# A change to a kernel

A Trainium2 kernel in Tile for eight cores. Each change is traced through the code before it is run; then its result is given, and at the end why.

## The inputs

From the reference program:

~~~python
kernel_name = 'mk_adj_resnorm_d2_adj_r2_a3da42'
~~~

The reference program's inputs, by name, type and shape, before any split over the cores:

~~~text
x: bfloat16 [4096, 64]
adj: bfloat16 [4096, 4096]
L0_gnn_W_gat: bfloat16 [64, 64]
L0_gnn_a_gat: bfloat16 [128, 1]
L0_gnn_w_ih_e: bfloat16 [192, 128]
L0_gnn_w_hh_e: bfloat16 [192, 64]
L0_gnn_b_ih_e: bfloat16 [192]
L0_gnn_b_hh_e: bfloat16 [192]
L0_gnn_w_ih_n: bfloat16 [192, 64]
L0_gnn_w_hh_n: bfloat16 [192, 64]
L0_gnn_b_ih_n: bfloat16 [192]
L0_gnn_b_hh_n: bfloat16 [192]
L1_gnn_t: bfloat16 [1]
~~~

## The kernel

This version passes the check below. Lines that stand in the diff are not repeated here, as marked.

~~~python
# ... lines 1 to 3 stand in the diff
BF = mybir.dt.bfloat16
F32 = mybir.dt.float32
ALU = mybir.AluOpType
ACT = mybir.ActivationFunctionType
NEG = 9000000000000000.0
# ... lines 9 to 247 stand in the diff
~~~

## The check

Each version is built for the chip and then run in the instruction-level simulator with its race detector on. The run must end, and the outputs must be finite and agree with the reference within bounds. A version can fail by a data race, a semaphore race, a deadlock, NaN or inf, wrong values, a read of memory that it has not written, or a refusal by the build. The simulator fills memory that was never written with NaN and refuses most reads of bytes that still belong to an earlier tile. Tile gives a tile its slot at its first write; tiles of one tag take their slots in the order in which the code first writes them, while other ready work may be reordered; a deadlock over slots is found when the kernel is built.

## Change 1, to the kernel above

~~~diff
--- before.py
+++ after.py
@@ -1,3 +1,4 @@
+import contextlib
 import concourse.bass as bass
 from concourse import mybir
 from concourse.masks import make_identity
@@ -9,239 +10,430 @@
 EPS = 1e-5
 NT = 4
 GROUPS = [list(range(8))]
+CHUNKS = {0: [(0, 8), (8, 16), (16, 24), (24, 32)], 1: [(0, 16), (16, 32)],
+          2: [(0, 16), (16, 32)], 3: [(0, 16), (16, 24), (24, 32)]}
+RELU_DVE = {(2, 1), (3, 0), (3, 1), (3, 2)}
 def input_shard_spec():
     return {"adj": (("core_a", "core_b", "hbm"), None)}
+class Op:
+    def __init__(self, eng, dur, due, deps, fn, take=None, give=None):
+        self.eng, self.dur, self.due, self.deps, self.fn = eng, dur, due, deps, fn
+        self.take, self.give, self.start, self.end = take, give, None, None
+class Graph:
+    def __init__(self):
+        self.ops = []
+    def add(self, eng, dur, due, deps, fn, **kw):
+        op = Op(eng, dur, due, [d for d in deps if d is not None], fn, **kw)
+        self.ops.append(op)
+        return op
+    def landed(self, at):
+        op = Op(None, 0, 0, [], None)
+        op.start, op.end = at, at
+        return op
+    def order(self, slots):
+        free, left, done = {}, list(self.ops), []
+        while left:
+            best = None
+            for i, op in enumerate(left):
+                if any(d.end is None for d in op.deps):
+                    continue
+                if op.take and slots[op.take] == 0:
+                    continue
+                at = free.get(op.eng, 0.0)
+                for d in op.deps:
+                    at = max(at, d.end + (0.0 if d.eng is None else 0.2 if d.eng == "PE" and op.eng != "PE" else 0.13))
+                key = (at, op.due, i)
+                if best is None or key < best[0]:
+                    best = (key, i, at)
+            _, i, at = best
+            op = left.pop(i)
+            op.start, op.end = at, at + op.dur
+            free[op.eng] = op.end
+            if op.take:
+                slots[op.take] -= 1
+            if op.give:
+                slots[op.give] += 1
+            done.append(op)
+        return sorted(done, key=lambda o: o.start)
 def kernel(tc, ins, outs):
     nc = tc.nc
     adj, x = ins["adj"], ins["x"]
     out = outs[0]
-    pid_g = nc.gpsimd.partition_id()
-    with (
-        tc.sbuf_pool(name="const", bufs=1) as cp,
-        tc.sbuf_pool(name="work", bufs=2) as wp,
-        tc.sbuf_pool(name="fn", bufs=3) as fp,
-        tc.psum_pool(name="pacc", bufs=2) as pap,
-        tc.psum_pool(name="pgate", bufs=2) as pgp,
-        tc.psum_pool(name="ptr", bufs=2) as ptp,
-        tc.psum_pool(name="pset", bufs=2) as psp,
-    ):
-        idb = cp.tile([128, 128], BF, name="idb")
+    E = mybir.EngineType
+    with contextlib.ExitStack() as stack:
+        cp = stack.enter_context(tc.sbuf_pool(name="const", bufs=1))
+        bp = stack.enter_context(tc.psum_pool(name="bank", bufs=1))
+        tp = stack.enter_context(tc.psum_pool(name="tr", bufs=2))
+        stack.enter_context(tc.manual_schedule(engines={E.PE, E.DVE, E.Activation, E.SP, E.Pool}))
+        def sb(name, shape, dt=F32):
+            return cp.tile(shape, dt, name=name)
+        aT = [sb(f"aT{t}", [128, 32, 128], BF) for t in range(NT)]
+        xq = sb("xq", [128, 32, 66], BF)
+        x_v = x[:, :].rearrange("(k p) f -> p k f", p=128)
+        wieT = sb("wieT", [128, 1, 192], BF)
+        for k0 in range(0, 32, 8):
+            nc.scalar.dma_start(out=xq[:, k0:k0 + 8, 0:64], in_=x_v[:, k0:k0 + 8, :])
+        for t in range(NT):
+            for c, (k0, k1) in enumerate(CHUNKS[t]):
+                nc.sync.dma_start_transpose(out=aT[t][:, k0:k1, :],
+                                            in_=adj[128 * t:128 * (t + 1), 128 * k0:128 * k1])
+                if (t, c) == (1, 0):
+                    nc.sync.dma_start_transpose(out=wieT[:], in_=ins["L0_gnn_w_ih_e"][:, :])
+        pid = nc.gpsimd.partition_id()
+        db = sb("db", [128, 4], BF)
+        nc.gpsimd.dma_start(out=db[:], in_=adj[:, :].flatten()[bass.ds(pid * 512, 512, 4097)]
+                            .rearrange("(t p) -> p t", p=128))
+        xo = sb("xo", [128, 4, 65], BF)
+        nc.gpsimd.dma_start(out=xo[:, :, 0:64],
+                            in_=x[bass.ds(pid * 512, 512), :].rearrange("(t p) f -> p t f", t=4))
+        idb = sb("idb", [128, 128], BF)
         make_identity(nc, idb[:])
-        nidb = cp.tile([128, 128], BF, name="nidb")
-        xq = cp.tile([128, 32, 66], BF, name="xq")
-        nc.gpsimd.memset(xq[:, :, 64:65], 1.0)
-        aT = [cp.tile([128, 32, 128], BF, name=f"aT{t}") for t in range(NT)]
-        x_v = x[:, :].rearrange("(k p) f -> p k f", p=128)
-        wieT = cp.tile([128, 1, 192], BF, name="wieT")
-        def load_a(t, k0, k1):
-            nc.sync.dma_start_transpose(out=aT[t][:, k0:k1, :],
-                                        in_=adj[128 * t:128 * (t + 1), 128 * k0:128 * k1])
-        def load_x(k0, k1):
-            nc.scalar.dma_start(out=xq[:, k0:k1, 0:64], in_=x_v[:, k0:k1, :])
-        for k0 in range(0, 32, 8):
-            load_a(0, k0, k0 + 8)
-            load_x(k0, k0 + 8)
-        load_a(1, 0, 16)
-        nc.sync.dma_start_transpose(out=wieT[:], in_=ins["L0_gnn_w_ih_e"][:, :])
-        load_a(1, 16, 32)
-        for t in range(2, NT):
-            load_a(t, 0, 16)
-            load_a(t, 16, 32)
-        x_own = cp.tile([128, 4, 64], BF, name="x_own")
-        nc.gpsimd.dma_start(out=x_own[:],
-                            in_=x[bass.ds(pid_g * 512, 512), :].rearrange("(t p) f -> p t f", t=4))
-        wnat = cp.tile([96, 3, 2, 64], BF, name="wnat")
+        wnat = sb("wnat", [96, 3, 2, 64], BF)
         for n, key in enumerate(("w_hh_e", "w_hh_n", "w_ih_n")):
-            nc.scalar.dma_start(out=wnat[:, n], in_=ins["L0_gnn_" + key][:, :].rearrange("(c p) f -> p c f", p=96))
-        wg = cp.tile([64, 64], BF, name="wg")
-        av = cp.tile([64, 2], BF, name="av")
-        nc.scalar.dma_start(out=wg[:], in_=ins["L0_gnn_W_gat"][:, :])
-        nc.scalar.dma_start(out=av[:], in_=ins["L0_gnn_a_gat"][:, :].rearrange("(c p) o -> p (c o)", p=64))
-        wh = cp.tile([66, 512], BF, name="wh")
-        nc.gpsimd.memset(wh[:], 0.0)
+            nc.gpsimd.dma_start(out=wnat[:, n], in_=ins["L0_gnn_" + key][:, :].rearrange("(c p) f -> p c f", p=96))
+        wg = sb("wg", [64, 64], BF)
+        av = sb("av", [64, 2], BF)
+        nc.gpsimd.dma_start(out=wg[:], in_=ins["L0_gnn_W_gat"][:, :])
+        nc.gpsimd.dma_start(out=av[:], in_=ins["L0_gnn_a_gat"][:, :].rearrange("(c p) o -> p (c o)", p=64))
+        wh = sb("wh", [66, 512], BF)
+        xT = sb("xT", [66, 4, 128], BF)
+        nhalf = sb("nhalf", [128, 1])
+        warm = sb("warm", [128, 128], BF)
+        wgT = sb("wgT", [64, 65], BF)
+        nc.vector.memset(warm[:], 0.0)
+        nc.vector.memset(xq[:, :, 64:65], 1.0)
+        nc.vector.memset(xo[:, :, 64:65], 1.0)
+        nc.vector.memset(wh[:], 0.0)
+        nc.vector.memset(xT[64:66, :, :], 1.0)
+        nc.vector.memset(nhalf[:], -0.5)
+        nc.vector.memset(wgT[:], 0.0)
         bias = {k: ins["L0_gnn_" + k][:].rearrange("(o f) -> o f", o=1)
                 for k in ("b_ih_e", "b_hh_e", "b_ih_n", "b_hh_n")}
-        nc.scalar.dma_start(out=wh[64:65, 0:192], in_=bias["b_ih_e"])
-        nc.scalar.dma_start(out=wh[64:65, 192:384], in_=bias["b_ih_n"])
-        nc.scalar.dma_start(out=wh[65:66, 0:128], in_=bias["b_hh_e"][:, 0:128])
-        nc.scalar.dma_start(out=wh[65:66, 192:320], in_=bias["b_hh_n"][:, 0:128])
-        nc.scalar.dma_start(out=wh[65:66, 384:448], in_=bias["b_hh_e"][:, 128:192])
-        nc.scalar.dma_start(out=wh[65:66, 448:512], in_=bias["b_hh_n"][:, 128:192])
-        nc.vector.tensor_scalar(nidb[:], idb[:], -1.0, None, ALU.mult)
-        nhalf = cp.tile([128, 1], F32, name="nhalf")
-        nc.gpsimd.memset(nhalf[:], -0.5)
-        xT = cp.tile([66, 4, 128], BF, name="xT")
-        nc.gpsimd.memset(xT[64:66, :, :], 1.0)
-        xo1 = cp.tile([128, 4, 65], BF, name="xo1")
-        xo2 = cp.tile([128, 4, 65], BF, name="xo2")
-        nc.gpsimd.memset(xo1[:, :, 64:65], 1.0)
-        nc.gpsimd.memset(xo2[:, :, 64:65], -1.0)
-        nc.gpsimd.tensor_copy(xo1[:, :, 0:64], x_own[:])
-        nc.gpsimd.tensor_copy(xo2[:, :, 0:64], x_own[:])
-        mine = cp.tile([128, 4, 64], BF, name="mine")
-        every = cp.tile([128, 4, 8, 64], BF, name="every")
-        wc = cp.tile([64, 192], BF, name="wc")
-        uu = cp.tile([128, 195], F32, name="uu")
-        def setup():
-            pw = psp.tile([64, 3, 2, 96], BF, name="pw")
+        nc.gpsimd.dma_start(out=wh[64:65, 0:192], in_=bias["b_ih_e"])
+        nc.gpsimd.dma_start(out=wh[64:65, 192:384], in_=bias["b_ih_n"])
+        nc.gpsimd.dma_start(out=wh[65:66, 0:128], in_=bias["b_hh_e"][:, 0:128])
+        nc.gpsimd.dma_start(out=wh[65:66, 192:320], in_=bias["b_hh_n"][:, 0:128])
+        nc.gpsimd.dma_start(out=wh[65:66, 384:448], in_=bias["b_hh_e"][:, 128:192])
+        nc.gpsimd.dma_start(out=wh[65:66, 448:512], in_=bias["b_hh_n"][:, 128:192])
+        tl = sb("tl", [128, 1])
+        nc.scalar.activation(tl[:], nhalf[:], ACT.Tanh)
+        B = [bp.tile([128, 512], F32, name=f"B{i}") for i in range(6)]
+        for i in range(26):
+            nc.tensor.matmul(B[5][:, 0:128], warm[:], warm[:], start=(i == 0), stop=(i == 25),
+                             skip_group_check=True)
+        g = Graph()
+        V, S, P, G = "DVE", "ACT", "PE", "POOL"
+        def dv(n, mode=1, ptr=0):
+            return (66 + n / mode) / 960 + 0.061 * ptr
+        def ac(n, psum=True):
+            return (n + (60 if psum else 112)) / 1200
+        def pe(n):
+            return n / 1950 + 0.01
+        l_d, l_x, l_w, l_b = (g.landed(v) for v in (12.0, 12.8, 15.0, 20.5))
+        df = sb("df", [128, 4])
+        dh = sb("dh", [128, 4])
+        cf = sb("cf", [128, 4, 4])
+        xcb = sb("xcb", [128, 4, 2, 65], BF)
+        xcf = sb("xcf", [128, 4, 2, 64])
+        idf = sb("idf", [128, 128])
+        o_df = g.add(V, dv(4), 12, [l_d], lambda: nc.vector.tensor_copy(df[:], db[:]))
+        o_c = [g.add(V, dv(4), 12, [l_d], fn) for fn in (
+            lambda: nc.vector.tensor_scalar(cf[:, :, 0], db[:], 0.0, -1.0, ALU.is_gt, ALU.mult),
+            lambda: nc.vector.tensor_scalar(cf[:, :, 1], db[:], 0.0, -1.0, ALU.is_lt, ALU.mult),
+            lambda: nc.vector.tensor_scalar(cf[:, :, 2], db[:], -1.0, 0.0, ALU.mult, ALU.min),
+            lambda: nc.vector.tensor_scalar(cf[:, :, 3], db[:], -1.0, None, ALU.mult),
+        )]
+        o_dh = g.add(V, dv(4), 28, [l_d], lambda: nc.vector.tensor_scalar(dh[:], db[:], 0.5, None, ALU.mult))
+        o_idf = g.add(V, dv(128), 13, [], lambda: nc.vector.tensor_copy(idf[:], idb[:]))
+        o_xcb = g.add(V, dv(520), 13, [l_x] + o_c, lambda: nc.vector.tensor_tensor(
+            xcb[:], xo[:].unsqueeze(2).to_broadcast([128, 4, 2, 65]),
+            cf[:, :, 0:2].unsqueeze(3).to_broadcast([128, 4, 2, 65]), ALU.mult))
+        o_xcf = g.add(V, dv(512), 13, [l_x] + o_c, lambda: nc.vector.tensor_tensor(
+            xcf[:], xo[:, :, 0:64].unsqueeze(2).to_broadcast([128, 4, 2, 64]),
+            cf[:, :, 2:4].unsqueeze(3).to_broadcast([128, 4, 2, 64]), ALU.mult))
+        winT = sb("winT", [64, 192], BF)
+        wc = sb("wc", [64, 192], BF)
+        uu = sb("uu", [128, 195])
+        nab = sb("nab", [64, 2, 128], BF)
+        pt = {}
+        def tr(key, shape, dt=BF):
+            pt[key] = tp.tile(shape, dt, name="tr")
+            return pt[key]
+        def f_w():
+            pw = tr("w", [64, 3, 2, 96])
             for n in range(3):
                 for c in range(2):
                     nc.tensor.transpose(pw[:, n, c, :], wnat[:, n, c, :], idb[0:96, 0:96])
-            pw3 = pw[:].rearrange("p n c f -> p n (c f)")
-            nc.vector.tensor_copy(wh[0:64, 0:384].rearrange("p (n f) -> p n f", n=2)[:, :, 0:128], pw3[:, 0:2, 0:128])
-            nc.vector.tensor_copy(wh[0:64, 384:512].rearrange("p (n f) -> p n f", n=2), pw3[:, 0:2, 128:192])
-            winT = cp.tile([64, 192], BF, name="winT")
-            nc.vector.tensor_copy(winT[:], pw3[:, 2, :])
-            px = psp.tile([64, 5, 128], BF, name="pw")
+        o_w = g.add(P, pe(576), 15, [l_w], f_w, take="tr")
+        def pw3():
+            return pt["w"][:].rearrange("p n c f -> p n (c f)")
+        o_wh = [g.add(S, ac(256), 16, [o_w], lambda: nc.scalar.copy(
+                    wh[0:64, 0:384].rearrange("p (n f) -> p n f", n=2)[:, :, 0:128], pw3()[:, 0:2, 0:128])),
+                g.add(S, ac(128), 16, [o_w], lambda: nc.scalar.copy(
+                    wh[0:64, 384:512].rearrange("p (n f) -> p n f", n=2), pw3()[:, 0:2, 128:192]))]
+        o_winT = g.add(S, ac(192), 16, [o_w] + o_wh, lambda: nc.scalar.copy(winT[:], pw3()[:, 2, :]), give="tr")
+        def f_x():
+            px = tr("x", [64, 5, 128])
             for s in range(4):
-                nc.tensor.transpose(px[:, s, :], x_own[:, s, :], idb[:])
+                nc.tensor.transpose(px[:, s, :], xo[:, s, 0:64], idb[:])
             nc.tensor.transpose(px[:, 4, 0:64], wg[:], idb[0:64, 0:64])
-            nc.vector.tensor_copy(xT[0:64, :, :], px[:, 0:4, :])
-            wgT = cp.tile([64, 65], BF, name="wgT")
-            nc.gpsimd.memset(wgT[:], 0.0)
-            nc.vector.tensor_copy(wgT[:, 0:64], px[:, 4, 0:64])
-            pc = psp.tile([128, 512], F32, name="pw")
-            nc.tensor.matmul(pc[0:64, 0:192], wgT[:, 0:64], winT[:], start=True, stop=True)
-            nc.vector.tensor_copy(wc[:], pc[0:64, 0:192])
-            nab = cp.tile([64, 2, 128], BF, name="nab")
-            nc.vector.tensor_scalar(nab[:], av[:].unsqueeze(2).to_broadcast([64, 2, 128]), -1.0, None, ALU.mult)
-            pu = psp.tile([128, 512], F32, name="pw")
+        o_x = g.add(P, pe(576), 15, [l_x, l_w], f_x, take="tr")
+        o_xT = g.add(S, ac(512), 16, [o_x], lambda: nc.scalar.copy(xT[0:64, :, :], pt["x"][:, 0:4, :]))
+        o_wgT = g.add(S, ac(64), 16, [o_x, o_xT], lambda: nc.scalar.copy(wgT[:, 0:64], pt["x"][:, 4, 0:64]), give="tr")
+        o_pc = g.add(P, pe(192), 17, [o_wgT, o_winT], lambda: nc.tensor.matmul(
+            tr("c", [64, 192], F32)[:], wgT[:, 0:64], winT[:], start=True, stop=True), take="tr")
+        o_wc = g.add(S, ac(192), 17, [o_pc], lambda: nc.scalar.copy(wc[:], pt["c"][:]), give="tr")
+        o_nab = g.add(V, dv(256), 16, [l_w], lambda: nc.vector.tensor_scalar(
+            nab[:], av[:].unsqueeze(2).to_broadcast([64, 2, 128]), -1.0, None, ALU.mult))
+        def f_u():
+            pu = tr("u", [128, 195], F32)
             for s in range(3):
                 nc.tensor.matmul(pu[:, 65 * s:65 * (s + 1)], nab[:, s % 2, :], wgT[:], start=True, stop=True,
                                  skip_group_check=True)
-            nc.vector.tensor_copy(uu[:], pu[:, 0:195])
+        o_u = g.add(P, pe(195), 17, [o_wgT, o_nab], f_u, take="tr")
+        o_uu = g.add(S, ac(195), 17, [o_u], lambda: nc.scalar.copy(uu[:], pt["u"][:]), give="tr")
         LO = (0, 65, 130, 194)
         WD = (65, 65, 64, 64)
-        def stream(t):
-            acc = pap.tile([128, 260], F32, name="acc")
-            a = aT[t]
-            first = True
-            for u in range(2):
-                ks = slice(16 * u, 16 * u + 16)
-                mp = fp.tile([128, 16, 128], BF, name="mp")
-                mn = fp.tile([128, 16, 128], BF, name="mn")
-                rl = fp.tile([128, 16, 128], BF, name="rl")
-                nh = 2 if t == 0 else 1
-                for h in range(nh):
-                    w = 16 // nh
-                    o = slice(w * h, w * h + w)
-                    i = slice(16 * u + w * h, 16 * u + w * h + w)
-                    nc.vector.tensor_scalar(mp[:, o, :], a[:, i, :], 0.0, None, ALU.is_gt)
-                    nc.vector.tensor_scalar(mn[:, o, :], a[:, i, :], 0.0, None, ALU.is_lt)
-                    nc.scalar.activation(rl[:, o, :], a[:, i, :], ACT.Relu)
-                for k in range(16):
-                    for f, src in enumerate((mp, mn, rl, a)):
-                        kk = 16 * u + k if f == 3 else k
-                        nc.tensor.matmul(acc[:, LO[f]:LO[f] + WD[f]], src[:, kk, :], xq[:, 16 * u + k, 0:WD[f]],
-                                         start=first, stop=False, skip_group_check=True)
-                        first = False
-            nf = fp.tile([128, 4, 128], BF, name="nf")
-            nc.gpsimd.tensor_tensor(nf[:, 3, :], a[:, bass.ds(pid_g * 4 + t, 1), :].rearrange("p k i -> p (k i)"),
-                                    nidb[:], ALU.mult)
-            nc.gpsimd.tensor_scalar(nf[:, 0, :], nf[:, 3, :], 0.0, -1.0, ALU.is_lt, ALU.mult)
-            nc.gpsimd.tensor_scalar(nf[:, 1, :], nf[:, 3, :], 0.0, -1.0, ALU.is_gt, ALU.mult)
-            nc.gpsimd.tensor_scalar(nf[:, 2, :], nf[:, 3, :], 0.0, None, ALU.min)
-            for f in range(4):
-                w = WD[f] if f < 3 else 65
-                nc.tensor.matmul(acc[:, LO[f]:LO[f] + w], nf[:, f, :], (xo1 if f < 3 else xo2)[:, t, 0:w],
-                                 start=False, stop=(f == 3), skip_group_check=True)
-            return acc
-        def tail(t, acc):
-            pg = pgp.tile([128, 512], F32, name="pg")
-            nc.tensor.matmul(pg[:], xT[:, t, :], wh[:], start=True, stop=False, skip_group_check=True)
-            pn = acc[:, 0:130].rearrange("p (c f) -> p c f", c=2)
+        bank = {0: (0, 0, 0, 0), 1: (1, 1, 1, 1), 2: (2, 2, 2, 2), 3: (0, 0, 1, 4)}
+        pgb = {0: 3, 1: 4, 2: 5, 3: 3}
+        acc_free = {}
+        def acc(t, f):
+            return B[bank[t][f]][:, LO[f]:LO[f] + WD[f]]
+        land = {}
+        at = {0: (11.8, 14.3, 15.3, 16.3), 1: (18.3, 20.4), 2: (22.3, 24.3), 3: (26.3, 27.4, 28.6)}
+        for t in range(NT):
+            for c in range(len(CHUNKS[t])):
+                land[t, c] = g.landed(at[t][c])
+        x_land = [g.landed(v) for v in (12.0, 13.0, 13.7, 14.4)]
+        clock = [12.5]
+        fn = {}
+        main = {}
+        def masks(t, c):
+            k0, k1 = CHUNKS[t][c]
+            n = (k1 - k0) * 128
+            for f, nm in enumerate(("mp", "mn", "rl")):
+                fn[f, t, c] = sb(f"{nm}{t}_{c}", [128, k1 - k0, 128], BF)
+            src = aT[t][:, k0:k1, :]
+            due = clock[0] - 1.5
+            fn["mp", t, c] = g.add(V, dv(n, 4), due, [land[t, c]], lambda: nc.vector.tensor_scalar(
+                fn[0, t, c][:], src, 0.0, None, ALU.is_gt))
+            fn["mn", t, c] = g.add(V, dv(n, 4), due, [land[t, c]], lambda: nc.vector.tensor_scalar(
+                fn[1, t, c][:], src, 0.0, None, ALU.is_lt))
+            if (t, c) in RELU_DVE:
+                fn["rl", t, c] = g.add(V, dv(n, 4), due + 0.3, [land[t, c]], lambda: nc.vector.tensor_scalar(
+                    fn[2, t, c][:], src, 0.0, None, ALU.max))
+            else:
+                fn["rl", t, c] = g.add(S, ac(n, False), due - 0.5, [land[t, c]], lambda: nc.scalar.activation(
+                    fn[2, t, c][:], src, ACT.Relu))
+        def products(t, c, f, first):
+            k0, k1 = CHUNKS[t][c]
+            dep = [land[t, c]] if f == 3 else [fn[("mp", "mn", "rl")[f], t, c]]
+            for h in range(k0, k1, 8):
+                def go(h=h):
+                    for k in range(h, h + 8):
+                        lhsT = aT[t][:, k, :] if f == 3 else fn[f, t, c][:, k - k0, :]
+                        nc.tensor.matmul(acc(t, f), lhsT, xq[:, k, 0:WD[f]], start=False, stop=False,
+                                         skip_group_check=True)
+                main.setdefault((t, f), []).append(
+                    g.add(P, pe(8 * WD[f]), clock[0], dep + [x_land[h // 8], first[f]], go))
+                clock[0] += pe(8 * WD[f])
+        def corrections(t, deps):
+            w = (E.PE,)
+            b = bank[t]
+            def go_b():
+                nc.tensor.matmul(B[b[0]][:, 0:130], idb[:], xcb[:, t].rearrange("p c f -> p (c f)"),
+                                 start=True, stop=False, skip_group_check=True)
+            pb = g.add(P, pe(130), clock[0], [o_xcb] + deps[b[0]], go_b)
+            if b[2] == b[3]:
+                def go_f():
+                    nc.tensor.matmul(B[b[2]][:, 130:258], idf[:], xcf[:, t].rearrange("p c f -> p (c f)"),
+                                     start=False, stop=False, skip_group_check=True)
+                pf = g.add(P, pe(512), clock[0], [o_xcf, o_idf, pb], go_f)
+                return [pb, pb, pf, pf]
+            pr = []
+            for f in (2, 3):
+                def go_1(f=f):
+                    nc.tensor.matmul(acc(t, f), idf[:], xcf[:, t, f - 2, :], start=True, stop=False,
+                                     skip_group_check=True)
+                pr.append(g.add(P, pe(256), clock[0], [o_xcf, o_idf] + deps[b[f]], go_1))
+            return [pb, pb] + pr
+        mine = sb("mine", [128, 4, 64], BF)
+        every = sb("every", [128, 4, 8, 64], BF)
+        def tail(t, end, readers):
+            last = t == NT - 1
+            w = {}
+            def W(name, shape, dt=F32):
+                w[name] = sb(f"{name}{t}", shape, dt)
+                return w[name]
+            pg = B[pgb[t]]
+            pn = B[bank[t][0]][:, 0:130].rearrange("p (c f) -> p c f", c=2)
+            accP = B[bank[t][0]][:, 0:130]
             cnt = pn[:, :, 64]
-            s_b = wp.tile([128, 2, 64], BF, name="s_b")
-            nc.scalar.copy(s_b[:], pn[:, :, 0:64])
-            pst = ptp.tile([128, 128], BF, name="pst")
-            nc.tensor.transpose(pst[:], s_b[:].rearrange("p c f -> p (c f)"), idb[:])
-            sT = wp.tile([128, 128], BF, name="sT")
-            nc.scalar.copy(sT[:], pst[:])
-            nc.tensor.matmul(pg[:, 0:192], sT[:], wieT[:, 0, :], start=False, stop=False, skip_group_check=True)
-            fe = wp.tile([128, 2], F32, name="fe")
-            jk = wp.tile([128, 130], F32, name="jk")
+            x_t = xo[:, t, 0:64]
+            A = {}
+            def op(name, eng, dur, before, deps, fnc, **kw):
+                A[name] = g.add(eng, dur, end - before, [A.get(d, None) if isinstance(d, str) else d for d in deps],
+                                fnc, **kw)
+            PN = main[t, 0] + main[t, 1]
+            RA = main[t, 2] + main[t, 3]
+            if not last:
+                PN = PN + RA
+            op("pgx", P, pe(512), 6.5, [o_xT, l_b, l_w] + o_wh + readers.get(pgb[t], []), lambda: nc.tensor.matmul(
+                pg[:], xT[:, t, :], wh[:], start=True, stop=False, skip_group_check=True))
+            s_b = W("s_b", [128, 2, 64], BF)
+            op("s_b", S, ac(128), 6.5, PN, lambda: nc.scalar.copy(s_b[:], pn[:, :, 0:64]))
+            sT = W("sT", [128, 128], BF)
+            op("T1", P, pe(128), 6.2, ["s_b"], lambda: nc.tensor.transpose(
+                tr(("s", t), [128, 128])[:], s_b[:].rearrange("p c f -> p (c f)"), idb[:]), take="tr")
+            op("sT", S, ac(128), 6.0, ["T1"], lambda: nc.scalar.copy(sT[:], pt["s", t][:]), give="tr")
+            op("gs", P, pe(192), 5.8, ["sT", "pgx"], lambda: nc.tensor.matmul(
+                pg[:, 0:192], sT[:], wieT[:, 0, :], start=False, stop=False, skip_group_check=True))
+            fe = W("fe", [128, 2])
+            jk = [W(f"jk{c}_", [128, 130]) for c in range(2)]
             for c in range(2):
-                nc.vector.scalar_tensor_tensor(jk[:], acc[:, 0:130], 1.0, uu[:, 65 * c:65 * c + 130],
-                                               ALU.mult, ALU.mult, accum_out=fe[:, c:c + 1])
-            ng = wp.tile([128, 2], F32, name="ng")
-            nc.vector.tensor_scalar(ng[:], cnt, 0.0, NEG, ALU.is_le, ALU.mult)
-            fl2 = wp.tile([128, 2], F32, name="fl2")
-            nc.vector.scalar_tensor_tensor(fl2[:], fe[:], 0.2, fe[:], ALU.mult, ALU.min)
-            fk = wp.tile([128, 2], F32, name="fk")
-            nc.vector.tensor_tensor(fk[:], fl2[:], ng[:], ALU.add)
-            mx = wp.tile([128, 1], F32, name="mx")
-            nc.vector.scalar_tensor_tensor(mx[:], fk[:, 0:1], NEG, fk[:, 1:2], ALU.min, ALU.min)
-            ex = wp.tile([128, 3], F32, name="ex")
-            nc.scalar.activation(ex[:, 1:3], fk[:], ACT.Exp, bias=mx[:], scale=-1.0)
-            den = wp.tile([128, 1], F32, name="den")
-            jk2 = wp.tile([128, 2], F32, name="jk2")
-            nc.vector.scalar_tensor_tensor(jk2[:], cnt, 1.0, ex[:, 1:3], ALU.max, ALU.mult, accum_out=den[:])
-            nc.vector.tensor_tensor(ex[:, 0:1], ex[:, 1:2], ex[:, 2:3], ALU.subtract)
-            ri = wp.tile([128, 1], F32, name="ri")
-            nc.vector.reciprocal(ri[:], den[:])
-            ww = wp.tile([128, 3], F32, name="ww")
-            nc.vector.tensor_scalar(ww[:], ex[:], ri[:], None, ALU.mult)
-            g1 = wp.tile([128, 64], F32, name="g1")
-            nc.vector.tensor_scalar(g1[:], acc[:, 130:194], ww[:, 0:1], None, ALU.mult)
-            gb = wp.tile([128, 64], BF, name="gb")
-            nc.vector.scalar_tensor_tensor(gb[:], acc[:, 194:258], ww[:, 2:3], g1[:], ALU.mult, ALU.add)
-            dv = wp.tile([128, 1], F32, name="dv")
-            nc.vector.tensor_copy(dv[:], acc[:, 258:259])
-            pgt = ptp.tile([64, 128], BF, name="pst")
-            nc.tensor.transpose(pgt[:], gb[:], idb[:])
-            gT = wp.tile([64, 128], BF, name="gT")
-            nc.scalar.copy(gT[:], pgt[:])
-            nc.tensor.matmul(pg[:, 192:384], gT[:], wc[:], start=False, stop=True, skip_group_check=True)
+                op(f"f{c}", V, dv(130), 6.6, PN + [o_uu], lambda c=c: nc.vector.scalar_tensor_tensor(
+                    jk[c][:], accP, 1.0, uu[:, 65 * c:65 * c + 130], ALU.mult, ALU.mult, accum_out=fe[:, c:c + 1]))
+            ng, fl2, fk = W("ng", [128, 2]), W("fl2", [128, 2]), W("fk", [128, 2])
+            op("ng", V, dv(2), 6.4, PN, lambda: nc.vector.tensor_scalar(ng[:], cnt, 0.0, NEG, ALU.is_le, ALU.mult))
+            op("fl2", V, dv(2), 6.2, ["f0", "f1"], lambda: nc.vector.scalar_tensor_tensor(
+                fl2[:], fe[:], 0.2, fe[:], ALU.mult, ALU.min))
+            op("fk", V, dv(2), 6.0, ["fl2", "ng"], lambda: nc.vector.tensor_tensor(fk[:], fl2[:], ng[:], ALU.add))
+            mx = W("mx", [128, 1])
+            op("mx", V, dv(2), 5.8, ["fk"], lambda: nc.vector.scalar_tensor_tensor(
+                mx[:], fk[:, 0:1], NEG, fk[:, 1:2], ALU.min, ALU.min))
+            ex = W("ex", [128, 3])
+            op("ex", S, ac(2), 5.6, ["mx"], lambda: nc.scalar.activation(
+                ex[:, 1:3], fk[:], ACT.Exp, bias=mx[:], scale=-1.0))
+            den, jk2, ri, ww = W("den", [128, 1]), W("jk2", [128, 2]), W("ri", [128, 1]), W("ww", [128, 3])
+            op("den", V, dv(2), 5.3, ["ex"], lambda: nc.vector.scalar_tensor_tensor(
+                jk2[:], cnt, 1.0, ex[:, 1:3], ALU.max, ALU.mult, accum_out=den[:]))
+            op("exd", V, dv(2), 5.3, ["ex"], lambda: nc.vector.tensor_tensor(
+                ex[:, 0:1], ex[:, 1:2], ex[:, 2:3], ALU.subtract))
+            op("ri", V, dv(1), 5.1, ["den"], lambda: nc.vector.reciprocal(ri[:], den[:]))
+            op("ww", V, dv(3, 1, 1), 4.9, ["ri", "exd"], lambda: nc.vector.tensor_scalar(
+                ww[:], ex[:], ri[:], None, ALU.mult))
+            g1, gb = W("g1", [128, 64]), W("gb", [128, 64], BF)
+            op("g1", S, ac(64), 4.7, ["ww"] + main[t, 2], lambda: nc.scalar.activation(
+                g1[:], acc(t, 2), ACT.Copy, scale=ww[:, 0:1]))
+            op("gb", V, dv(64, 1, 1), 4.5, ["g1"] + main[t, 3], lambda: nc.vector.scalar_tensor_tensor(
+                gb[:], acc(t, 3), ww[:, 2:3], g1[:], ALU.mult, ALU.add))
+            gT = W("gT", [64, 128], BF)
+            op("T2", P, pe(128), 4.2, ["gb"], lambda: nc.tensor.transpose(
+                tr(("g", t), [64, 128])[:], gb[:], idb[:]), take="tr")
+            op("gT", S, ac(128), 4.0, ["T2"], lambda: nc.scalar.copy(gT[:], pt["g", t][:]), give="tr")
+            th, t1, npre, nn = (W(n, [128, 2, s]) for n, s in (("th", 128), ("t1", 64), ("npre", 64), ("nn", 64)))
             pg2 = pg[:, 0:384].rearrange("p (a f) -> p a f", a=2)
-            th = wp.tile([128, 2, 128], F32, name="th")
-            nc.scalar.activation(th[:], pg2[:, :, 0:128], ACT.Tanh, scale=0.5)
-            t1 = wp.tile([128, 2, 64], F32, name="t1")
-            nc.vector.scalar_tensor_tensor(t1[:], th[:, :, 0:64], 1.0,
-                                           pg[:, 384:512].rearrange("p (a f) -> p a f", a=2), ALU.add, ALU.mult)
-            npre = wp.tile([128, 2, 64], F32, name="npre")
-            nc.vector.scalar_tensor_tensor(npre[:], t1[:], 0.5, pg2[:, :, 128:192], ALU.mult, ALU.add)
-            nn = wp.tile([128, 2, 64], F32, name="nn")
-            nc.scalar.activation(nn[:], npre[:], ACT.Tanh)
-            dn = wp.tile([128, 2, 64], F32, name="dn")
-            nc.vector.tensor_tensor(dn[:], x_own[:, t, :].unsqueeze(1).to_broadcast([128, 2, 64]), nn[:], ALU.subtract)
-            zd = wp.tile([128, 2, 64], F32, name="zd")
-            nc.vector.scalar_tensor_tensor(zd[:], th[:, :, 64:128], 1.0, dn[:], ALU.add, ALU.mult)
-            s1 = wp.tile([128, 2, 64], F32, name="s1")
-            nc.vector.scalar_tensor_tensor(s1[:], zd[:], 0.5, nn[:], ALU.mult, ALU.add)
-            s2 = wp.tile([128, 64], F32, name="s2")
-            nc.vector.tensor_tensor(s2[:], s1[:, 0, :], s1[:, 1, :], ALU.add)
-            y = wp.tile([128, 64], F32, name="y")
-            nc.vector.scalar_tensor_tensor(y[:], s2[:], dv[:], x_own[:, t, :], ALU.mult, ALU.add)
-            st = wp.tile([128, 6], F32, name="st")
-            nc.vector.bn_stats(st[:], y[:])
-            mv = wp.tile([128, 2], F32, name="mv")
-            nc.vector.bn_aggr(mv[:], st[:])
-            qv = wp.tile([128, 1], F32, name="qv")
-            nc.vector.tensor_scalar(qv[:], mv[:, 1:2], (0.81 + EPS) / 0.81, EPS * EPS / 0.81, ALU.mult, ALU.add)
-            rs = wp.tile([128, 1], F32, name="rs")
-            nc.gpsimd.tensor_tensor(rs[:], qv[:], nhalf[:], ALU.pow)
-            nc.vector.tensor_scalar(mine[:, t, :], y[:], mv[:, 0:1], rs[:], ALU.subtract, ALU.mult)
-        accs = {0: stream(0)}
-        setup()
-        for t in range(1, NT):
-            accs[t] = stream(t)
-            tail(t - 1, accs[t - 1])
-        for n, src in enumerate([aT[t][:, k, 127:128] for t in range(NT) for k in ((7, 15, 23, 31) if t == 0 else (15, 31))]
-                                + [wieT[:, 0, 191:192]]):
-            nc.gpsimd.tensor_copy(every[:, 0, 0, n:n + 1], src)
-        tail(NT - 1, accs[NT - 1])
+            pgh = pg[:, 384:512].rearrange("p (a f) -> p a f", a=2)
+            dn, zd, s1 = (W(n, [128, 2, 64]) for n in ("dn", "zd", "s1"))
+            y = W("y", [128, 64])
+            def gru(a, b, sfx, deps, due):
+                s, n = slice(a, b), b - a
+                op("th" + sfx, S, ac(128 * n), due, deps, lambda: nc.scalar.activation(
+                    th[:, s, :], pg2[:, s, 0:128], ACT.Tanh, scale=0.5))
+                op("t1" + sfx, V, dv(64 * n), due - 0.4, ["th" + sfx], lambda: nc.vector.scalar_tensor_tensor(
+                    t1[:, s, :], th[:, s, 0:64], 1.0, pgh[:, s, :], ALU.add, ALU.mult))
+                op("np" + sfx, V, dv(64 * n), due - 0.7, ["t1" + sfx], lambda: nc.vector.scalar_tensor_tensor(
+                    npre[:, s, :], t1[:, s, :], 0.5, pg2[:, s, 128:192], ALU.mult, ALU.add))
+                op("nn" + sfx, S, ac(64 * n, False), due - 1.0, ["np" + sfx], lambda: nc.scalar.activation(
+                    nn[:, s, :], npre[:, s, :], ACT.Tanh))
+            def blend(a, b, sfx, due, pool=False):
+                s, n = slice(a, b), b - a
+                if pool:
+                    op("dn" + sfx, G, 0.4, due, ["nn" + sfx, l_x], lambda: nc.gpsimd.tensor_tensor(
+                        dn[:, s, :], x_t.unsqueeze(1).to_broadcast([128, n, 64]), nn[:, s, :], ALU.subtract))
+                else:
+                    op("dn" + sfx, V, dv(64 * n), due, ["nn" + sfx, l_x], lambda: nc.vector.tensor_tensor(
+                        dn[:, s, :], x_t.unsqueeze(1).to_broadcast([128, n, 64]), nn[:, s, :], ALU.subtract))
+                op("zd" + sfx, V, dv(64 * n), due - 0.3, ["dn" + sfx], lambda: nc.vector.scalar_tensor_tensor(
+                    zd[:, s, :], th[:, s, 64:128], 1.0, dn[:, s, :], ALU.add, ALU.mult))
+                op("s1" + sfx, V, dv(64 * n), due - 0.6, ["zd" + sfx], lambda: nc.vector.scalar_tensor_tensor(
+                    s1[:, s, :], zd[:, s, :], 0.5, nn[:, s, :], ALU.mult, ALU.add))
+            if not last:
+                op("gg", P, pe(192), 3.7, ["gT", "gs", o_wc], lambda: nc.tensor.matmul(
+                    pg[:, 192:384], gT[:], wc[:], start=False, stop=True, skip_group_check=True))
+                gru(0, 2, "", ["gg"], 3.4)
+                blend(0, 2, "", 2.2)
+                s2 = W("s2", [128, 64])
+                op("s2", V, dv(64), 1.4, ["s1"], lambda: nc.vector.tensor_tensor(
+                    s2[:], s1[:, 0, :], s1[:, 1, :], ALU.add))
+                op("y", V, dv(64, 1, 1), 1.2, ["s2", o_df], lambda: nc.vector.scalar_tensor_tensor(
+                    y[:], s2[:], df[:, t:t + 1], x_t, ALU.mult, ALU.add))
+            else:
+                gru(0, 1, "e", ["gs"], 5.6)
+                blend(0, 1, "e", 4.4)
+                xe, xd, omd, zx, base, mm = (W(n, [128, 64]) for n in ("xe", "xd", "omd", "zx", "base", "mm"))
+                op("xe", V, dv(64, 1, 1), 3.6, ["s1e", o_df], lambda: nc.vector.scalar_tensor_tensor(
+                    xe[:], s1[:, 0, :], df[:, t:t + 1], x_t, ALU.mult, ALU.add))
+                op("xd", V, dv(64, 1, 1), 5.0, [o_dh, l_x], lambda: nc.vector.tensor_scalar(
+                    xd[:], x_t, dh[:, t:t + 1], None, ALU.mult))
+                op("gg", P, pe(192), 3.7, ["gT", "gs", "npe", o_wc], lambda: nc.tensor.matmul(
+                    pg[:, 192:384], gT[:], wc[:], start=False, stop=True, skip_group_check=True))
+                gru(1, 2, "n", ["gg"], 3.4)
+                op("omd", V, dv(64, 1, 1), 2.95, ["thn", o_dh], lambda: nc.vector.tensor_scalar(
+                    omd[:], th[:, 1, 64:128], 1.0, dh[:, t:t + 1], ALU.subtract, ALU.mult))
+                op("zx", V, dv(64), 2.5, ["thn", "xd"], lambda: nc.vector.scalar_tensor_tensor(
+                    zx[:], th[:, 1, 64:128], 1.0, xd[:], ALU.add, ALU.mult))
+                op("base", V, dv(64), 2.4, ["zx", "xe"], lambda: nc.vector.tensor_tensor(
+                    base[:], zx[:], xe[:], ALU.add))
+                op("mm", V, dv(64), 2.0, ["nnn", "omd"], lambda: nc.vector.tensor_tensor(
+                    mm[:], omd[:], nn[:, 1, :], ALU.mult))
+                op("y", V, dv(64), 1.6, ["mm", "base"], lambda: nc.vector.tensor_tensor(
+                    y[:], base[:], mm[:], ALU.subtract))
+            st, mv, qv, rs = W("st", [128, 6]), W("mv", [128, 2]), W("qv", [128, 1]), W("rs", [128, 1])
+            op("st", V, dv(64), 1.2, ["y"], lambda: nc.vector.bn_stats(st[:], y[:]))
+            op("mv", V, dv(8), 1.0, ["st"], lambda: nc.vector.bn_aggr(mv[:], st[:]))
+            op("qv", V, dv(1), 0.8, ["mv"], lambda: nc.vector.tensor_scalar(
+                qv[:], mv[:, 1:2], (0.81 + EPS) / 0.81, EPS * EPS / 0.81, ALU.mult, ALU.add))
+            op("rs", G, 0.505, 0.6, ["qv"], lambda: nc.gpsimd.tensor_tensor(rs[:], qv[:], nhalf[:], ALU.pow))
+            op("out", V, dv(64, 1, 2), 0.0, ["rs"], lambda: nc.vector.tensor_scalar(
+                mine[:, t, :], y[:], mv[:, 0:1], rs[:], ALU.subtract, ALU.mult))
+            return A
+        FREE = {b: [] for b in range(6)}
+        tails = {}
+        for t in range(NT):
+            first = corrections(t, FREE)
+            for c in range(len(CHUNKS[t])):
+                if t < NT - 1:
+                    masks(t, c)
+                    for f in (3, 0, 1, 2):
+                        products(t, c, f, first)
+                else:
+                    masks(t, c)
+            if t == NT - 1:
+                for fs in ((0, 1), (2,), (3,)):
+                    for c in range(len(CHUNKS[t])):
+                        for f in fs:
+                            products(t, c, f, first)
+            end = clock[0] + (6.5, 6.5, 7.5, 4.7)[t]
+            tails[t] = A = tail(t, end, FREE)
+            FREE[bank[t][0]] = [A[n] for n in ("s_b", "f0", "f1", "ng", "den", "g1", "gb")]
+            FREE[pgb[t]] = [A[n] for n in (("npe", "npn") if t == NT - 1 else ("np", "th", "t1"))]
+        marks = []
+        for t in range(NT):
+            for c, (k0, k1) in enumerate(CHUNKS[t]):
+                marks.append((aT[t][:, k1 - 1, 127:128], land[t, c]))
+        marks.append((wieT[:, 0, 191:192], land[1, 0]))
+        m_ops = [g.add(G, 0.124, 0.0, [lnd], lambda n=n, s=s: nc.gpsimd.tensor_copy(every[:, 0, 0, n:n + 1], s))
+                 for n, (s, lnd) in enumerate(marks)]
+        hold = {}
+        def enter():
+            hold["cc"] = stack.enter_context(
+                tc.collective(replica_groups=GROUPS, shared_outs=[every[:]], sems=NT))
+        o_cc = g.add(G, 0.1, 0.0, m_ops, enter)
+        ready = g.add("X", 2.5, 0.0, [o_cc], lambda: None)
         out_v = out[:, :].rearrange("(r t p) f -> t p r f", r=8, t=4)
-        pieces = [(0, 3), (3, 4)]
-        with tc.collective(replica_groups=GROUPS, shared_outs=[every[:]], sems=len(pieces)) as cc:
-            incs = []
-            for n, (a, b) in enumerate(pieces):
-                for t in range(a, b):
-                    inc = cc.remote_dma_broadcast_einops(every[:, t], mine[:, t, :], remote_sem=cc.sems[n],
-                                                         repeat="R p f -> S p R f")
-                    if t == a:
-                        incs.append(0)
-                    incs[-1] += inc
-            for n, (a, b) in enumerate(pieces):
-                cc.wait_inc(cc.sems[n], incs[n], acquire=[every[:, t] for t in range(a, b)])
+        def send(t):
+            cc = hold["cc"]
+            inc = cc.remote_dma_broadcast_einops(every[:, t], mine[:, t, :], remote_sem=cc.sems[t],
+                                                 repeat="R p f -> S p R f")
+            cc.wait_inc(cc.sems[t], inc, acquire=[every[:, t]])
+            nc.sync.dma_start(out=out_v[t], in_=every[:, t])
+        prev = None
         for t in range(NT):
-            nc.sync.dma_start(out=out_v[t], in_=every[:, t])
+            prev = g.add(G, 0.1, 100.0 + t, [tails[t]["out"], ready, prev], lambda t=t: send(t))
+        order = g.order({"tr": 2})
+        if False:
+            for o in order:
+                print(o.eng, o.start, o.end)
+        for op in order:
+            op.fn()
~~~

### Trace

1. Hunks in order.
 - Imports `contextlib`; adds `CHUNKS`, `RELU_DVE`, and `Op`/`Graph`, a Python list scheduler that decides emission order.
 - Pools become `const` (SBUF, bufs=1), `bank` (six one-bank tiles B0..B5) and `tr` (2 slots), under `tc.manual_schedule`.
 - Loads: weights (except `wieT`) and biases move to the gpsimd queue. New `db` (adj diagonal), and `xo` [128,4,65] replaces `x_own`, `xo1`, `xo2`. Memsets move to vector. 26 warm-up matmuls go into B5.
 - Diagonal correction becomes `cf`, `xcb`, `xcf`, `idf`, used by matmuls that open each accumulation.
 - Setup copies go to ACT; masks get their own tile per chunk; tile 3's products go to banks 0, 1 and 4.
 - The tail is a graph, with separate e/n halves for t=3.
 - The collective is entered mid-stream with `sems=NT`; each `send(t)` does broadcast, wait and output DMA.

2. Diagonal address. `adj.flatten()[bass.ds(pid*512, 512, 4097)]`: row r, column pid*512+r is flat 4096r + pid*512 + r, which matches. For pid=7, r=511 it is 2093567+3584 = 2097151, the last element of 512*4096. In bounds. The destination `p t` of [128,4] agrees.

3. Correction signs. The old `nf3` = -d, and the f=3 product with `xo2` gave -d·x. The old f=0 was -(nf3<0) = -(d>0); the new `cf[:,:,0]` is (d>0)·-1. f=1 is -(d<0) in both. f=2 is min(-d,0) in both. f=3 is -d·x in both. The old column 258 served only `dv` (the diagonal), now `df` from `db`. WD[3] is 64, so column 258 is neither written nor read. Equal.

4. Operand legality. `xcb` takes `xo` as [4, 2 (step 0), 65] and `cf` as [4, 2, 65 (step 0)]: three free dims each, both SBUF, both starting at partition 0. `idf` and `xcf` are both fp32 and `idb` and `xcb` both bf16, so each matmul has one dtype. `gb`, `f0`, `f1` and `den` have one PSUM input each. GpSimd work (`rs`, marks) touches SBUF only.

5. PSUM bits. For t=0, `go_b` with start=True on B0 0:130 clears the whole bank's bits. `go_f` depends on `pb` and writes 130:258 with start=False, so it overwrites. Could a product land before its opening? `products` depends on `first[f]` = pb or pf, and PE keeps matmuls in program order. For t=3, banks 0, 1 and 4 each get their own start=True. Columns LO[f]..LO[f]+WD[f] are 0:65, 65:130, 130:194, 194:258, matching the `xcb` and `xcf` layout.

6. Bank reuse. Tile 3 uses B0, B1, B4, plus B3 for gates. `corrections(3)` waits on FREE[0] (s_b, f0, f1, ng, den, g1, gb of t=0), FREE[1] (same for t=1) and FREE[4] (np, th, t1 of t=1). `pgx` of t=3 waits on FREE[3]. Are all readers listed? Accumulator reads are exactly those seven; gate reads are th, t1, np. Yes. B5's warm-up precedes every graph op. Six banks plus two `tr` slots make eight.

7. Emission order. Tile draws dependencies from emission order, so a missing graph edge could emit a read before its write. `op` silently drops unknown names through `A.get(d, None)`. Names for t=0: s_b, T1, sT, pgx, gs, f0, f1, fl2, ng, fk, mx, ex, den, exd, ri, ww, g1, gb, T2, gT, gg, th, t1, np, nn, dn, zd, s1, s2, y, st, mv, qv, rs, out: each is created before it is named. For t=3: "the"→"t1e"→"npe"→"nne"→"dne"→"zde"→"s1e"→"xe"; "thn", "omd", "zx", "base", "nnn", "mm": all exist. `gg` names "npe", created by the earlier `gru(0,1,"e")`. Every duration is positive, so sorting by start keeps each dependency ahead.

8. Slots of `tr`. Can a take sort before the give that frees it? Yes: `slots` is credited when the giver is placed, while the taker's `at` ignores the giver's end. A taker that does not depend on the giver may carry an earlier start than it. Does that make a cycle? The giver is placed only once all its dependencies are placed, and the taker starts no earlier than `free["PE"]`, so every PE op the giver needs is ahead of the taker on PE. The giver sits on ACT and no ACT op ahead of it waits on the taker. The slot wait resolves. The last reader is always the giver: o_winT depends on o_wh and o_wgT on o_xT. The scheduler itself cannot run dry, since w and x are released without a third slot.

9. Late binding. `masks`, `corrections`, `products` and `tail` are functions, so t, c and src are per call; loop variables inside use `h=h`, `f=f`, `c=c`, and marks use `n=n, s=s`. `G` is "POOL" and `g` remains the graph. Closed.

10. Unwritten bytes. `xo` column 64, `xq` column 64, `xT` 64:66, `wgT` column 64 and all of `wh` are set by vector memsets; the bias DMAs are emitted after the `wh` memset, and rows 0:64 by o_wh before `pgx`. `xq` column 65 is never read. `uu` has 195 columns and c=1 reads 65:195. `jk`, `fe` and `ex` are written before being read.

11. Last-tile algebra. s1n = ½(1+th)x + ½(1-th)n. `zx` = (th+1)·x·d/2, `omd` = (th-1)·d/2, `mm` = omd·n, y = zx + xe - mm. This equals x + d(s1e+s1n). `the` reads columns 0:128 after `gs`; `thn` reads 192:320 after `gg`. Correct.

12. Space. aT 32 KiB, masks 3·8·4 = 96 KiB, xq about 4, tails about 26, and the rest about 12: roughly 170 KiB of about 208. Tile names with suffixes (jk20, jk0_0, t10, s10) do not collide.

13. Collective. Marks read `aT[t][:, k1-1, 127:128]` for 4+2+2+3 chunks plus wieT: 12 columns of `every`, all before `enter`. So no transpose remains in flight when readiness is given, which the Trainium skill demands of remote writes beside transposes. m_ops wait only on DMAs.

14. Sends. send(0) can be emitted before rs of t=3, as due=100 only breaks ties. On every core the order is send0, wait0, send1, wait1, and so on; wait0 needs only the peers' send0, which precedes any wait there. No cycle, even if the wait holds Pool. Each piece has its own `cc.sems[t]`, so no wait can be met by another piece. `acquire=[every[:, t]]` orders the SP output DMA. The marks lie in every[:,0] and precede entry. ExitStack closes the collective before the schedule and the pools.

15. Weighing. No certain fault was found. The riskiest new access is tile 3's overwriting of B0, B1 and B4, closed by `[o_xcb] + deps[b[0]]` and `deps[b[f]]`. Residual risk is in the builder: compute emitted inside an open collective, and slot takes emitted before gives. The forecast is a pass.

Verdict before the run: it passes the check (chance of passing: 77 in 100).

### Result

The version passed the check.

## Why change 1 passed

A near version read memory that it had not written, or went out of bounds:

~~~text
concourse.bass_interp.WorkerFailure: Worker process crashed during simulation: 1 (exit code 1), 2 (exit code 1), 3 (exit code 1), 4 (exit code 1), 5 (exit code 1), 6 (exit code 1), 7 (exit code 1), 8 (exit code 1)
Worker 1 raised RuntimeError: Attempt to read data for sbuf tensor wh_146 (id: 18) accessed memory that's partially uninitialized
(The other workers' errors are in this exception's `raised`, and on stderr.)
~~~

From that version to this one:

~~~diff
--- before.py
+++ after.py
@@ -104,5 +104,5 @@
         nc.vector.memset(xq[:, :, 64:65], 1.0)
         nc.vector.memset(xo[:, :, 64:65], 1.0)
-        nc.vector.memset(wh[64:66, :], 0.0)
+        nc.vector.memset(wh[:], 0.0)
         nc.vector.memset(xT[64:66, :, :], 1.0)
         nc.vector.memset(nhalf[:], -0.5)
~~~

The place most easily broken is the gate weight tile. `o_wh` copies into rows 0:64 only columns 0:128, 192:320 and 384:512. That is 384 of 512 columns, so 128:192 and 320:384 get no copy there. `pgx` nevertheless multiplies `xT[:, t, :]` by all of `wh[:]`. Those two blocks must be zero, because the input parts of the candidate gates are added later by `gs` and `gg`.

`nc.vector.memset(wh[:], 0.0)` supplies the zeros. It also covers row 65 at the same columns, which no bias DMA writes.

The near version had `nc.vector.memset(wh[64:66, :], 0.0)`, leaving 64 rows by 128 columns unwritten. Its message, `sbuf tensor wh_146` "partially uninitialized", names the tile but not the reader. The reader is likely the first `pgx`, the only kind of instruction that reads `wh`. The rule is the checker's, from the message: most reads of bytes never written are refused, this one of `wh` among them. The code shows which bytes.

The other risks close in code. Tile 3's openings wait for the listed readers of B0, B1 and B4. Each piece has its own `cc.sems[t]`. `cc.wait_inc` only declares a count, and the output DMA waits through `acquire=[every[:, t]]`.

On a chip. No chip run of this version is shown, and a pass in the simulator leaves that open.

The trace in hindsight. Step 10 decided it: "all of `wh` are set by vector memsets". Its addition "rows 0:64 by o_wh" is false for 128 of 512 columns, so it missed why the full memset is needed.

Step 12: "tails about 26" is about 30 KiB with padding, "the rest about 12" is about 15, and "roughly 170 KiB" is about 177, still below 208.

Step 14 speaks of wait0 in a running order. `cc.wait_inc` executes nothing by default, so that cycle test was unneeded.

Step 8's claim that the early take resolves rests on a guess about the builder. The pass shows that this emission order builds and runs, and also settles the doubt about compute emitted inside the open collective.

To carry over. When a memset of a matmul operand is moved or narrowed, subtract the column ranges of every other write into it (here copies and DMAs) ahead of the matmul, per row range, from the range the matmul reads; whatever remains must still be written before that read, here by the memset.
